# A change to a kernel

A Trainium2 kernel in raw Bass. Each change is traced through the code before it is run; then its result is given, and at the end why.

## The inputs

The reference program's inputs, by name, type and shape:

~~~text
x: float32 [6250, 256]
src: int32 [200000]
dst: int32 [200000]
edge_weight: float32 [200000]
L0_gnn_W: float32 [256, 256]
L0_mix_Wq: float32 [256, 256]
L0_mix_Wkv: float32 [512, 256]
L0_mix_Wproj: float32 [256, 256]
L0_mix_bproj: float32 [256]
L0_ffn_W_fx: float32 [256, 512]
L0_ffn_b_fx: float32 [512]
L0_ffn_W_x: float32 [256, 512]
L0_ffn_b_x: float32 [512]
L0_ffn_W_slice: float32 [64, 64]
L0_ffn_b_slice: float32 [64]
L0_ffn_W_q: float32 [64, 64]
L0_ffn_W_k: float32 [64, 64]
L0_ffn_W_v: float32 [64, 64]
L0_ffn_W_out: float32 [512, 256]
L0_ffn_b_out: float32 [256]
L0_ffn_temperature: float32 [1, 8, 1, 1]
L1_gnn_c1_w1: float32 [256, 256]
L1_gnn_c1_b1: float32 [256]
L1_gnn_c1_w2: float32 [256, 256]
L1_gnn_c1_b2: float32 [256]
L1_gnn_c1_g: float32 [256]
L1_gnn_c1_b: float32 [256]
L1_gnn_bn1_g: float32 [256]
L1_gnn_bn1_b: float32 [256]
L1_gnn_c2_w1: float32 [256, 256]
L1_gnn_c2_b1: float32 [256]
L1_gnn_c2_w2: float32 [256, 256]
L1_gnn_c2_b2: float32 [256]
L1_gnn_c2_g: float32 [256]
L1_gnn_c2_b: float32 [256]
L1_gnn_bn2_g: float32 [256]
L1_gnn_bn2_b: float32 [256]
L1_mix_wq: float32 [256, 256]
L1_mix_wk: float32 [256, 256]
L1_mix_wv: float32 [256, 256]
L1_mix_wo: float32 [256, 256]
L1_mix_bo: float32 [256]
L1_mix_ln_k_g: float32 [64]
L1_mix_ln_k_b: float32 [64]
L1_mix_ln_v_g: float32 [64]
L1_mix_ln_v_b: float32 [64]
L1_ffn_gamma: float32 [256]
L1_ffn_beta: float32 [256]
L1_ffn_Wr: float32 [256, 8]
L1_ffn_br: float32 [8]
L1_ffn_W1: float32 [8, 256, 512]
L1_ffn_b1: float32 [8, 512]
L1_ffn_W2: float32 [8, 512, 256]
L1_ffn_b2: float32 [8, 256]
~~~

## The kernel

This version passes the check below. Parts that the changes do not touch are left out, as marked.

~~~python
import concourse.bass as bass
from concourse import mybir
from contextlib import ExitStack, contextmanager
F32 = mybir.dt.float32
I32 = mybir.dt.int32
I16 = mybir.dt.int16
BF16 = mybir.dt.bfloat16
ALU = mybir.AluOpType
ACT = mybir.ActivationFunctionType
AX = mybir.AxisListType
P = 128
NODES = 6250
EDGES = 200000
C = 256
KC = C // P
TILES = -(-NODES // P)
LAST = NODES - (TILES - 1) * P
PADDED = TILES * P
# ... lines 19 to 25 stand in the diff
SUB_EDGES = 104
# ... lines 27 to 33 stand in the diff
VIRTUAL = 4 * SLOTS
DENSE_FROM = HYBRID_TRIPS * 4 * P * SUB
EPS = 1e-5
HEADS0, HD0 = 8, 32
SLICES, SH = 64, 8
HEADS1, HD1 = 4, 64
EXPERTS, HID = 8, 512
FT = HID // P
SLOT_TILES = (2 * PADDED + EXPERTS * (P - 1)) // P
# ... lines 43 to 48 left out
def start_at_two(engine, *sems):
    for s in sems:
        engine.sem_inc(s, 2)
# ... lines 52 to 55 left out
def carry(engine, k):
    engine.sem_inc(k.carried, 1)
# ... lines 58 to 138 left out
def stage(nc):
    sems = []
    with ExitStack() as ctx:
        def sem(name):
            sems.append(ctx.enter_context(nc.semaphore(name)))
            return sems[-1]
        sb = lambda name, shape, dt=F32: ctx.enter_context(nc.sbuf_tensor(name, shape, dt))
# ... lines 146 to 156 left out
def nodes(k, t, tiles=1):
    return k.sums_t[:, :, t * P:(t + tiles) * P] if isinstance(t, int) else k.sums_t[:, :, bass.ds(t * P, tiles * P)]
def setup_stage(nc, k):
    DC = CHUNKS * SUB
    E = SUB_EDGES
    with stage(nc) as (sb, pb, sem):
        dst = sb("dst", [P, GROUPS * SUB], I32)
        part = sb("part", [P, 2, GROUPS * SUB], I32)
        low = sb("low", [P, GROUPS * SUB], BF16)
        high = sb("high", [P, GROUPS * SUB], BF16)
        count_b = sb("count_b", [P, P, 16], BF16)
        low_hot = [sb(f"low_hot{u}", [P, P, 16], BF16) for u in range(2)]
# ... lines 169 to 196 left out
        s_part, s_lh, s_node, s_spans, s_turned, s_step, s_bounds, s_moved = (sem(n) for n in (
            "parts_int", "parts_ready", "nodes_ready", "spans_ready", "spans_turned", "bound_steps", "bounds_ready", "bounds_moved"))
        s_hot, s_free, s_deg, s_degs, s_r, s_half = (sem(n) for n in ("hot_ready", "hot_free", "deg_ready", "deg_copied", "root_ready", "half_ready"))
# ... lines 200 to 202 left out
        with nc.Block() as block:
            @block.sync
            def _(sp):
# ... lines 206 to 218 left out
                sp.dma_start(k.dense_code, code[0:E, :]).then_inc(s_stored, 16)
# ... lines 220 to 225 left out
            def _(pool):
# ... lines 227 to 231 left out
                for j in range(SUB):
                    nc.gpsimd.memset(offs[:, j:j + 1], float(OFFS[j])).then_inc(s_offs, 1)
# ... lines 234 to 250 left out
            def _(dve):
# ... lines 252 to 255 left out
                nc.vector.tensor_copy(low[:, :], part[:, 0, :]).then_inc(s_lh, 1)
# ... lines 257 to 276 left out
                for e, op in enumerate((ALU.min, ALU.max, ALU.max, ALU.min, ALU.min, ALU.max)):
                    valid = P if e < 3 else E
                    first = (e % 3) * P
                    nc.vector.tensor_reduce(spans_t[:, e:e + 1], turned[e // 3][0:CHUNKS, first:first + valid], AX.X, op).then_inc(s_step, 1)
# ... lines 281 to 284 left out
                nc.vector.tensor_scalar(late_t[:, 1:2], late_t[:, 0:1], float(WINDOW), None, ALU.is_ge).then_inc(s_step, 1)
                nc.vector.scalar_tensor_tensor(late_t[:, 3:4], late_t[:, 2:3], -3.0 * SLOT_W, spans_t[:, 3:4], ALU.mult, ALU.add).then_inc(s_step, 1)
                nc.vector.tensor_scalar(spans_t[:, 2:3], spans_t[:, 2:3], float(MARGIN + 1), None, ALU.add).then_inc(s_step, 1)
                dve.wait_ge(s_step, 11)
                nc.vector.tensor_scalar(bounds_i[:, 0, 0:1], spans_t[:, 0:1], float(MARGIN), None, ALU.add).then_inc(s_bounds, 1)
                nc.vector.tensor_scalar(bounds_i[:, 0, 1:2], spans_t[:, 0:1], float(MARGIN + WINDOW - OFFS[-1]), None, ALU.add).then_inc(s_bounds, 1)
                nc.vector.tensor_tensor(bounds_i[:, 0, 2:3], spans_t[:, 2:3], late_t[:, 1:2], ALU.mult).then_inc(s_bounds, 1)
                nc.vector.tensor_scalar(bounds_i[:, 1, 0:1], spans_t[:, 3:4], float(MARGIN), None, ALU.add).then_inc(s_bounds, 1)
                nc.vector.tensor_scalar(bounds_i[:, 1, 1:2], late_t[:, 3:4], float(MARGIN + SLOT_W), None, ALU.add).then_inc(s_bounds, 1)
                nc.vector.tensor_scalar(bounds_i[:, 1, 2:3], spans_t[:, 5:6], float(MARGIN + 1), None, ALU.add).then_inc(s_bounds, 1)
                dve.wait_ge(s_lh, 2)
                dve.wait_ge(s_iota, 1)
                with dve.Fori(0, TRIPS) as i:
                    for u in range(2):
# ... lines 299 to 302 left out
                        nc.vector.tensor_tensor(high_hot[u][:, :, :], count_b[:, 0:TILES, :],
                                                high[:, cols].unsqueeze(1).to_broadcast([P, TILES, 16]),
                                                ALU.is_equal).then_inc(s_hot, 1)
# ... lines 306 to 308 left out
                nc.vector.tensor_scalar(bound_f[:, :, :, 0], bound_i[:, :, :, 0], float(-MARGIN), None, ALU.add).then_inc(s_code, 1)
                nc.vector.tensor_scalar(bound_f[:, :, :, 1], bound_i[:, :, :, 1], float(SLOT_W // 2 - MARGIN), None, ALU.add).then_inc(s_code, 1)
# ... lines 311 to 317 left out
                nc.vector.tensor_scalar(inside[:, 0, :], within[:, 0, :], float(WINDOW), None, ALU.is_lt).then_inc(s_code, 1)
# ... lines 319 to 357 left out
            def _(pe):
                pe.sem_inc(s_free, 2)
# ... lines 360 to 365 left out
                with pe.Fori(0, TRIPS) as i:
                    for u in range(2):
                        pe.wait_ge(s_hot, 2 * i + u + 1)
# ... lines 369 to 374 left out
def steps_of(i, size, more=0):
    return slice(size * i + more, size * (i + 1) + more) if isinstance(i, int) else bass.ds(size * i + more, size)
class Gather:
    def __init__(self, nc, k, name, weighted, turn, sb, pb, sem):
        self.nc, self.k, self.weighted, self.turn = nc, k, weighted, turn
# ... lines 380 to 387 left out
        self.s_turn, self.s_equal, self.s_hot, self.s_total, self.s_by_node, self.s_turned, self.s_added = (sem(f"{name}_{n}") for n in (
# ... lines 389 to 397 left out
    def gather(self, pool):
        nc, k = self.nc, self.k
        with pool.Fori(0, HYBRID_TRIPS) as i:
            for b in range(2):
                pool.wait_ge(self.s_edge[b], 32 * i + 32)
                for j in range(2):
                    pool.wait_ge(self.s_free[j], 2 * i + b + 2)
                    pool.sem_inc(self.s_turn, 1)
# ... lines 406 to 410 left out
    def make_hot(self, dve, i, n):
        nc, b, j = self.nc, n // 2, n % 2
        mine = slice(SUB * j, SUB * (j + 1))
        shape = [P, SUB, WINDOW]
        hot = self.hot[:, j, :, :]
        if j == 0:
            dve.wait_ge(self.s_edge[b], 32 * i + 32)
        if not isinstance(i, int) or 4 * i + n > 0:
            dve.wait_ge(self.s_total, 4 * i + n)
        equal = nc.vector.tensor_tensor(hot, self.k.window_id[:, :].unsqueeze(1).to_broadcast(shape), self.within[b][:, mine].unsqueeze(2).to_broadcast(shape),
                                        ALU.is_equal)
        if self.weighted:
            equal.then_inc(self.s_equal, 1)
            dve.wait_ge(self.s_equal, 4 * i + n + 1)
            weight = self.edge[b][:, 2, mine].bitcast(F32).unsqueeze(2).to_broadcast(shape)
            equal = nc.vector.tensor_tensor(hot, hot, weight, ALU.mult)
        equal.then_inc(self.s_hot, 1)
    def first_node(self, dve, c):
        return dve.value_load(self.k.bounds[0:1, steps_of(3 * c, 1)], min_val=MARGIN, max_val=MARGIN + PADDED)
    def add(self, dve, i, n, count):
# ... lines 431 to 434 left out
        out = k.sums_all[:, :, bass.ds(first, WINDOW)]
        nc.vector.tensor_tensor(out, out, self.total[j][:, C:C + KC * WINDOW].rearrange("p (a n) -> p a n", a=KC), ALU.add).then_inc(self.s_added, 1)
    def copy_total(self, act, i, n):
        j = n % 2
        act.wait_ge(self.s_total, 4 * i + n + 2)
        act.sem_inc(self.s_free[j], 1)
        act.wait_ge(self.s_turned, 4 * i + n + 1)
        self.nc.scalar.activation(self.by_node[j][:, :], self.total[j][0:WINDOW, 0:C], ACT.Copy).then_inc(self.s_by_node, 1)
    def start_tensor(self, pe):
        pe.sem_inc(self.s_total, 1)
        pe.sem_inc(self.s_turned, 2)
        for j in range(2):
            pe.sem_inc(self.s_free[j], 2)
    def multiply(self, pe, i, n):
        b, j = n // 2, n % 2
        pe.wait_ge(self.s_hot, 4 * i + n + 1)
        pe.wait_ge(self.k.s_rows[j], 256 * (self.turn * HYBRID_TRIPS + i) + 128 * b + 128)
        for m in range(SUB):
            last = self.nc.tensor.matmul(self.total[j][0:WINDOW, 0:C], self.hot[:, j, m, :], self.rows[:, j, m, :], start=(m == 0), stop=(m == SUB - 1))
        last.then_inc(self.s_total, 1)
    def turn_total(self, pe, i, n):
# ... lines 456 to 458 left out
        for a in range(KC):
            last = self.nc.tensor.transpose(self.total[j][:, C + a * WINDOW:C + (a + 1) * WINDOW], self.by_node[j][:, a * P:(a + 1) * P], self.k.ident[0:WINDOW, 0:WINDOW])
        last.then_inc(self.s_turned, 1)
class Dense:
    def __init__(self, nc, k, name, weighted, s_added, sb, pb, sem):
        self.nc, self.k, self.weighted, self.s_added = nc, k, weighted, s_added
        E = SUB_EDGES
        spare = k.x[:, :, :].rearrange("p t c -> p (t c)")
        place = [0]
        def cut(n):
# ... lines 469 to 488 stand in the diff
        sp.wait_ge(self.s_hot, 4 * s + 1)
        mine = steps_of(s, 4 * SUB)
        sp.dma_start(self.code[:, :], k.dense_code[:, mine]).then_inc(self.s_meta, 16)
        sp.dma_start(self.low[:, :], k.late_dram[1, 0:SUB_EDGES, steps_of(s, 4 * SUB, CHUNKS * SUB)]).then_inc(self.s_meta, 16)
        if self.weighted:
            sp.dma_start(self.weight[:, :].bitcast(I32), k.ins["dense_edges"][0:SUB_EDGES, 2, mine]).then_inc(self.s_meta, 16)
    def start_vector(self, dve):
        dve.sem_inc(self.s_hot, 1)
    def split_weights(self, dve, s):
        nc = self.nc
        for r in range(3):
            rest = self.weight if r == 0 else self.rest[r - 1]
            nc.vector.tensor_copy(self.piece[r][:, :], rest[:, :]).then_inc(self.s_piece, 1)
            if r < 2:
                dve.wait_ge(self.s_piece, 5 * s + 2 * r + 1)
# ... lines 504 to 525 stand in the diff
        first = dve.value_load(k.bounds[0:1, steps_of(3 * (4 * s + c + CHUNKS), 1)], min_val=MARGIN, max_val=MARGIN + PADDED)
        if c == 0:
            dve.wait_ge(self.s_turned, s + 1)
        dve.wait_ge(self.s_added, count + 1)
        out = k.sums_all[:, :, bass.ds(first, SLOTS)]
        more = self.out[:, C:C + KC * VIRTUAL].rearrange("p (a v) -> p a v", a=KC)[:, :, c * SLOTS:(c + 1) * SLOTS]
# ... lines 532 to 538 stand in the diff
    def copy_by_slot(self, act, s):
# ... lines 540 to 550 stand in the diff
            fill_bank(self.nc, self.bank[b], b, self.code_hot[u], self.heavy[u] if self.weighted else [self.low_hot[u]]).then_inc(self.s_bank, 1)
    def multiply(self, pe, s, first, last):
        if first == 0:
            pe.wait_ge(self.s_block, 12 * s + 15)
            if not isinstance(s, int) or s > 0:
                pe.wait_ge(self.s_added, 8 * s + 1)
        for t in range(first, last):
            product = self.nc.tensor.matmul(self.out[0:VIRTUAL, 0:C], self.block[:, t, :], self.k.rows[:, t, :], start=(t == 0), stop=(t == TILES - 1))
        if last == TILES:
            product.then_inc(self.s_out, 1)
    def turn(self, pe, s):
        pe.wait_ge(self.s_by_slot, s + 1)
# ... lines 563 to 566 left out
def fill_bank(nc, bank, b, code_hot, low_hots):
    subs = Dense.BANKS[b]
    for n, j in enumerate(subs):
        low, high = max(OFFS[j], b * SLOT_W), min(OFFS[j] + SLOT_W, (b + 1) * SLOT_W)
        for r, low_hot in enumerate(low_hots):
            last = nc.tensor.matmul(bank[:, (low - b * SLOT_W) * TILES:(high - b * SLOT_W) * TILES], low_hot[:, :, j],
                                    code_hot[:, j, (low - OFFS[j]) * TILES:(high - OFFS[j]) * TILES],
                                    start=(n == 0 and r == 0), stop=(n == len(subs) - 1 and r == len(low_hots) - 1), skip_group_check=True)
    return last
class Late:
    def __init__(self, nc, k, name, g, d, sem):
        self.nc, self.k, self.name, self.g, self.d = nc, k, name, g, d
        spare = k.x[:, :, :].rearrange("p t c -> p (t c)")
        place = [0]
        def cut(n):
            place[0] += n
            return spare[:, place[0] - n:place[0]]
        n = 2 * CHUNKS * SUB
        self.left, self.low, self.weight = (cut(n) for f in range(3))
        self.block = cut(TILES * SLOTS).rearrange("p (t v) -> p t v", v=SLOTS)
        self.code_hot = cut(CODES * SUB).rearrange("p (j c) -> p j c", j=SUB)
        self.low_hot = cut(P * SUB).rearrange("p (c j) -> p c j", j=SUB)
        self.by_slot = cut(C)[0:SLOTS]
        self.code = cut(SUB)
        self.s_load, self.s_v, self.s_p = (sem(f"{name}_late_{n}") for n in ("loaded", "vector", "tensor"))
    def load(self, sp):
# ... lines 593 to 596 left out
        sp.dma_start(self.low, k.late_dram[1]).then_inc(self.s_load, 16)
# ... lines 598 to 620 left out
    def vector(self, dve, added):
        nc, k, d = self.nc, self.k, self.d
        def body(w, c, values):
# ... lines 624 to 626 left out
            nc.vector.tensor_tensor(self.low_hot, k.low_id[:, :, :], self.low[:, mine].unsqueeze(1).to_broadcast([P, P, SUB]), ALU.is_equal).then_inc(self.s_v, 1)
            dve.wait_ge(self.s_v, v + 1)
            if d.weighted:
                nc.vector.tensor_tensor(self.low_hot, self.low_hot, self.weight[:, mine].unsqueeze(1).to_broadcast([P, P, SUB]), ALU.mult).then_inc(self.s_v, 1)
            else:
                dve.sem_inc(self.s_v, 1)
            nc.vector.tensor_scalar(self.left[:, mine], self.left[:, mine], float(-CODES), None, ALU.add).then_inc(self.s_v, 1)
            nc.vector.tensor_tensor(self.code_hot, k.code_id[:, :].unsqueeze(1).to_broadcast([P, SUB, CODES]), self.code.unsqueeze(2).to_broadcast([P, SUB, CODES]),
                                    ALU.is_equal).then_inc(self.s_v, 1)
# ... lines 636 to 647 left out
            dve.sem_inc(self.s_v, 1)
# ... lines 649 to 669 left out
def hybrid_stage(nc, k, name, weighted, turn, sb, pb, sem, work):
    g = Gather(nc, k, name, weighted, turn, sb, pb, sem)
    d = Dense(nc, k, name, weighted, g.s_added, sb, pb, sem)
# ... lines 673 to 681 left out
    def of_tile(tiles, n, do, *args):
        if n < len(tiles):
            do(*args, *tiles[n])
    with nc.Block() as block:
        @block.sync
        def _(sp):
            g.load_edges(sp, 0, 0)
            d.load_codes(sp, 0)
            work.load(sp, 0, 0, P)
            g.load_edges(sp, 0, 1)
            def body(i, tiles, more):
                if more:
                    d.load_codes(sp, i + 1)
                of_tile(tiles, 1, work.load, sp)
                if more:
                    g.load_edges(sp, i + 1, 0)
                if len(tiles) == 2:
                    work.load(sp, 2 * i + 2, 0, P)
                if more:
# ... lines 701 to 707 left out
        def _(dve):
            nc.vector.memset(k.sums_all[:, :, :], 0.0).then_inc(g.s_added, 1)
            d.start_vector(dve)
            g.make_hot(dve, 0, 0)
            g.make_hot(dve, 0, 1)
            for c in range(4):
                d.make_hot(dve, 0, c)
            def body(i, tiles, more):
                g.add(dve, i, 0, 8 * i)
# ... lines 717 to 722 stand in the diff
                of_tile(tiles, 0, work.vector, dve, 3)
                g.add(dve, i, 2, 8 * i + 2)
# ... lines 725 to 739 stand in the diff
        @block.scalar
        def _(act):
            for c in range(4):
                d.copy_block(act, 0, c)
            def body(i, tiles, more):
                g.copy_total(act, i, 0)
                of_tile(tiles, 0, work.scalar, act, 0)
                of_tile(tiles, 0, work.scalar, act, 1)
                g.copy_total(act, i, 1)
                of_tile(tiles, 0, work.scalar, act, 2)
                g.copy_total(act, i, 2)
                of_tile(tiles, 1, work.scalar, act, 0)
                d.copy_by_slot(act, i)
                of_tile(tiles, 0, work.scalar, act, 3)
                of_tile(tiles, 1, work.scalar, act, 1)
                if more:
                    d.copy_block(act, i + 1, 0)
                g.copy_total(act, i, 3)
                if more:
                    d.copy_block(act, i + 1, 1)
                of_tile(tiles, 1, work.scalar, act, 2)
                if more:
                    d.copy_block(act, i + 1, 2)
                    d.copy_block(act, i + 1, 3)
                of_tile(tiles, 1, work.scalar, act, 3)
            iterations(act, body)
            work.end_scalar(act)
        @block.tensor
        def _(pe):
            g.start_tensor(pe)
            d.start_tensor(pe)
            work.start_tensor(pe)
            for c in range(4):
                d.build(pe, 0, c)
            def body(i, tiles, more):
                g.multiply(pe, i, 0)
                of_tile(tiles, 0, work.tensor, pe, 0)
                d.multiply(pe, i, cuts[0], cuts[1])
                g.turn_total(pe, i, 0)
                of_tile(tiles, 0, work.tensor, pe, 1)
# ... lines 780 to 799 left out
                of_tile(tiles, 1, work.tensor, pe, 2)
                if more:
                    d.build(pe, i + 1, 2)
                of_tile(tiles, 1, work.tensor, pe, 3)
                if more:
# ... lines 805 to 809 left out
def residents(nc, k, ctx):
    sb = lambda name, shape, dt=F32: ctx.enter_context(nc.sbuf_tensor(name, shape, dt))
    k.carried = ctx.enter_context(nc.semaphore("carried_waits"))
    k.s_rows = [ctx.enter_context(nc.semaphore(f"rows_gathered{j}")) for j in range(2)]
    k.x = sb("x", [P, TILES, C])
    k.bounds = sb("bounds", [1, 6 * CHUNKS], I32)
    k.late_next = sb("late_next", [1, 2 * CHUNKS + 2], I32)
    k.window_id = sb("window_id", [P, WINDOW])
    k.low_id = sb("low_id", [P, P, SUB], BF16)
    k.code_id = sb("code_id", [P, CODES], BF16)
# ... lines 820 to 832 left out
    k.bn_scale = sb("bn_scale", [P, KC])
    k.bn_shift = sb("bn_shift", [P, KC])
    k.gate = sb("gate", [P, TILES, 2])
    k.slot = sb("slot", [P, TILES, 2], I32)
    k.expert_of = sb("expert_of", [P, SLOT_TILES], I32)
    k.s_scattered = ctx.enter_context(nc.semaphore("rows_scattered"))
    k.s_returned = [ctx.enter_context(nc.semaphore(f"rows_returned{u}")) for u in range(2)]
    k.s_stored = [ctx.enter_context(nc.semaphore(f"expert_rows_stored{u}")) for u in range(2)]
# ... lines 841 to 848 stand in the diff
    k.soft = wide[:, 0:TILES * 2 * C].rearrange("p (t c) -> p t c", c=2 * C)
def row_stats(nc, k, t):
    return nc.vector.bn_stats(at(k.raw, t), at(k.x, t))
def row_moments(nc, dve, k, s_step):
    done = [0]
    def step(instruction):
        instruction.then_inc(s_step, 1)
        done[0] += 1
# ... lines 857 to 883 left out
def keys_stage(nc, k):
    with stage(nc) as (sb, pb, sem):
# ... lines 886 to 903 left out
        s_xn, s_turned, s_xt, s_row, s_kv, s_neg, s_exp, s_val, s_key, s_sum = (sem(f"ky_{n}") for n in (
            "rows_ready", "rows_turned", "turned_copied", "table_row", "kv_ready", "negative_ready",
            "exp_ready", "value_copied", "key_ready", "context_added"))
        with nc.Block() as block:
            @block.sync
            def _(sp):
# ... lines 910 to 912 left out
                for u in range(2):
                    sp.sem_inc(s_kept[u], 16)
# ... lines 915 to 966 left out
            def _(pe):
# ... lines 968 to 996 left out
                pe.sem_inc(s_done, 1)
# ... lines 998 to 1001 left out
class Attention0:
    def __init__(self, nc, k, sb, pb, sem):
        self.nc, self.k = nc, k
        spare = k.slices[:, :, :].rearrange("p q c -> p (q c)")
# ... lines 1006 to 1024 left out
        (self.s_turned, self.s_t, self.s_q, self.s_neg, self.s_exp, self.s_phi, self.s_prod, self.s_den_sum, self.s_max, self.s_den, self.s_qn,
         self.s_qt, self.s_qnt, self.s_out, self.s_x, self.s_bias) = (sem(f"at_{n}") for n in (
# ... lines 1027 to 1035 left out
    def start_tensor(self, pe):
        for s in (self.s_turned, self.s_t, self.s_q, self.s_phi, self.s_qt, self.s_qnt, self.s_out, self.s_x):
            pe.sem_inc(s, 1)
        for s in self.s_stored:
            pe.sem_inc(s, 16)
# ... lines 1041 to 1046 left out
    def scalar(self, act, step, t, u, rows):
# ... lines 1048 to 1055 left out
        if step == 2:
            act.wait_ge(self.s_qt, t + 2)
            act.wait_ge(self.s_out, t + 1)
# ... lines 1059 to 1065 left out
    def vector(self, dve, step, t, u, rows):
# ... lines 1067 to 1085 left out
        if step == 3:
            dve.wait_ge(self.s_x_in[u], 8 * (t - u) + 16)
            dve.wait_ge(self.s_out, t + 2)
# ... lines 1089 to 1091 left out
    def tensor(self, pe, step, t, u, rows):
# ... lines 1093 to 1111 left out
        if step == 3:
# ... lines 1113 to 1116 left out
            last.then_inc(self.s_out, 1)
# ... lines 1118 to 1120 left out
def first_update_stage(nc, k):
    PART = 7
    with stage(nc) as (sb, pb, sem):
# ... lines 1124 to 1128 left out
        s_agg, s_out, s_x, s_stats, s_step, s_rstd = (
            sem(f"fu_{n}") for n in ("sums_copied", "out_ready", "x_updated", "stats_ready", "moment_steps", "rstd"))
        with nc.Block() as block:
# ... lines 1132 to 1168 left out
            def _(pe):
                start_at_two(pe, s_out)
                pe.wait_ge(s_w, 16)
                def head(t, u, i):
# ... lines 1173 to 1176 left out
                    last.then_inc(s_out, 1)
# ... lines 1178 to 1229 left out
def slices_stage(nc, k, token, logits):
    with stage(nc) as (sb, pb, sem):
# ... lines 1232 to 1240 left out
        s_one, s_xn, s_turned, s_xt, s_lg, s_biased, s_top, s_off, s_exp, s_sum, s_inv, s_soft, s_kept, s_tok, s_xk = (sem(f"sw_{n}") for n in (
            "ones_set", "rows_ready", "rows_turned", "turned_copied", "logits_ready", "bias_added", "maximum_ready", "maximum_subtracted",
            "exp_ready", "exp_summed", "sum_inverted", "softmax_ready", "softmax_kept", "tokens_added", "rows_copied"))
        by_head = lambda ap: ap.rearrange("p (h g) -> p h g", h=SH)
        wide = lambda ap: ap.unsqueeze(2).to_broadcast([P, SH, SLICES])
        with nc.Block() as block:
# ... lines 1247 to 1256 left out
            def _(dve):
# ... lines 1258 to 1264 left out
                def logits_less_maximum(t, u):
# ... lines 1266 to 1272 left out
                    nc.vector.tensor_tensor(by_head(logit[u][:, :]), by_head(logit[u][:, :]), wide(top[u][:, :]), ALU.subtract).then_inc(s_off, 1)
                def tail(t, u, rows):
# ... lines 1275 to 1281 left out
                    nc.vector.tensor_tensor(by_head(soft[u][:, :]), by_head(exp[u][:, :]), wide(den[u][:, 1, :]), ALU.mult).then_inc(s_soft, 1)
# ... lines 1283 to 1442 left out
def second_update_stage(nc, k):
    with stage(nc) as (sb, pb, sem):
# ... lines 1445 to 1450 left out
        s_soft, s_turned, s_copied, s_out, s_add, s_x, s_stats, s_step, s_rstd = (sem(f"su_{n}") for n in (
            "softmax_copied", "softmax_turned", "turned_copied", "out_ready", "out_added", "x_updated", "stats_ready", "moment_steps", "rstd"))
        with nc.Block() as block:
# ... lines 1454 to 1496 left out
            def _(pe):
# ... lines 1498 to 1504 left out
                def tail(t, u, rows):
# ... lines 1506 to 1509 left out
                    last.then_inc(s_out, 1)
                pipelined(pe, head, tail)
class Keys1:
# ... lines 1513 to 1525 left out
        self.s_turned, self.s_t, self.s_ps, self.s_bn, self.s_mv, self.s_eps, self.s_mid, self.s_root, self.s_rs, self.s_kv, self.s_sum = (sem(f"la_{n}") for n in (
            "row_turned", "turned_copied", "kv_products", "bn_ready", "variance_ready", "eps_added", "mean_subtracted", "root_ready",
            "scale_ready", "kv_ready", "product_added"))
# ... lines 1529 to 1536 left out
    def start_tensor(self, pe):
        for s in (self.s_turned, self.s_t, self.s_ps, self.s_mid, self.s_sum):
            pe.sem_inc(s, 1)
# ... lines 1540 to 1553 left out
    def vector(self, dve, step, t, u, rows):
        nc, kv, kv_ps, bn, mv, rs = self.nc, self.kv, self.kv_ps, self.bn, self.mv, self.rs
        by_head = lambda ap: ap.rearrange("p (h d) -> p h d", d=HD1)
        over = lambda ap: ap.unsqueeze(2).to_broadcast([P, 8, HD1])
        if step == 1:
            dve.wait_ge(self.s_ps, t + 2)
            for h in range(8):
                last = nc.vector.bn_stats(bn[:, h, :], kv_ps[:, HD1 * h:HD1 * (h + 1)])
            last.then_inc(self.s_bn, 1)
            dve.wait_ge(self.s_bn, t + 1)
            carry(dve, self.k)
            for h in range(8):
                last = nc.vector.bn_aggr(mv[:, h, :], bn[:, h, :])
            last.then_inc(self.s_mv, 1)
            dve.wait_ge(self.s_mv, t + 1)
# ... lines 1569 to 1575 stand in the diff
            dve.wait_ge(self.s_mid, t + 2)
            nc.vector.tensor_tensor(by_head(kv[:, :]), by_head(kv[:, :]), over(rs[:, 2, :]), ALU.mult).then_inc(self.s_kv, 1)
    def tensor(self, pe, step, t, u, rows):
        nc, k, kv, product = self.nc, self.k, self.kv, self.product
        if step == 0:
            pe.wait_ge(self.s_rows[u], 8 * (t - u) + 16)
            pe.wait_ge(self.s_mid, t + 1)
            for a in range(KC):
# ... lines 1584 to 1604 left out
def table1_stage(nc, k):
    with stage(nc) as (sb, pb, sem):
# ... lines 1607 to 1616 left out
        s_xn, s_turned, s_xt, s_h, s_pre, s_row = (sem(f"ta_{n}") for n in (
            "rows_ready", "rows_turned", "turned_copied", "products_ready", "bias_added", "table_row"))
        with nc.Block() as block:
            @block.sync
            def _(sp):
                sp.dma_start(w[:, :, :], k.ins["L1_gnn_c1_w1"].rearrange("(k p) n -> p k n", p=P)).then_inc(s_w, 16)
                sp.dma_start(b1[:, :], k.ins["L1_gnn_c1_b1"].partition_broadcast(P)).then_inc(s_w, 16)
                for u in range(2):
                    sp.sem_inc(s_kept[u], 16)
# ... lines 1626 to 1677 left out
def attention_matrix(nc, k, product, banks):
    spare = k.x[:, :, :].rearrange("p t c -> p (t c)")
    place = [0]
    def cut(n):
        place[0] += n
        return spare[:, place[0] - n:place[0]]
# ... lines 1684 to 1782 left out
def convolve_stage(nc, k, name, w2_in, b2_in, gamma1, beta1, gamma2, beta2, scale, shift, last=False):
    CHUNK = 448
    CHUNKS = PADDED // CHUNK
    SHORT = NODES - (CHUNKS - 1) * CHUNK
    chunk = lambda c: k.sums_t[:, :, c * CHUNK:(c + 1) * CHUNK] if isinstance(c, int) else k.sums_t[:, :, bass.ds(c * CHUNK, CHUNK)]
    with stage(nc) as (sb, pb, sem):
# ... lines 1789 to 1795 left out
        s_out, s_h, s_stats = (sem(f"{name}_{n}") for n in ("out_ready", "h_ready", "stats_ready"))
        with nc.Block() as block:
# ... lines 1798 to 1827 left out
            def _(pe):
                start_at_two(pe, s_out)
                pe.wait_ge(s_w, 32)
                def head(c, u, i):
# ... lines 1832 to 1835 left out
                    last.then_inc(s_out, 1)
# ... lines 1837 to 1854 left out
def table2_stage(nc, k, scale, shift):
    with stage(nc) as (sb, pb, sem):
# ... lines 1857 to 1862 left out
        s_w, s_h, s_out, s_pre, s_row = (sem(f"tb_{n}") for n in ("weights_loaded", "h_ready", "out_ready", "bias_added", "table_row"))
        with nc.Block() as block:
# ... lines 1865 to 1894 left out
            def _(pe):
                start_at_two(pe, s_out)
                pe.wait_ge(s_w, 32)
                def head(t, u, i):
# ... lines 1899 to 1902 left out
                    last.then_inc(s_out, 1)
                pipelined(pe, head, no_tail)
class Mix1:
    def __init__(self, nc, k, sb, pb, sem):
# ... lines 1907 to 1911 left out
        bank, spare = pb("as_bank"), pb("as_spare")
# ... lines 1913 to 1917 left out
        self.s_turned, self.s_t, self.s_out, self.s_x, self.s_bias = (sem(f"as_{n}") for n in (
# ... lines 1919 to 1924 left out
    def start_tensor(self, pe):
        for s in (self.s_turned, self.s_t, self.s_out, self.s_x):
            pe.sem_inc(s, 1)
        for s in self.s_stored:
            pe.sem_inc(s, 16)
# ... lines 1930 to 1935 left out
    def scalar(self, act, step, t, u, rows):
        nc = self.nc
        if step == 0:
            act.wait_ge(self.s_turned, t + 2)
            act.wait_ge(self.s_out, t + 1)
# ... lines 1941 to 1947 left out
    def vector(self, dve, step, t, u, rows):
        nc = self.nc
        if step == 1:
            dve.wait_ge(self.s_x_in[u], 8 * (t - u) + 16)
            dve.wait_ge(self.s_out, t + 2)
# ... lines 1953 to 1956 left out
    def tensor(self, pe, step, t, u, rows):
# ... lines 1958 to 1964 left out
        if step == 1:
# ... lines 1966 to 1969 left out
            last.then_inc(self.s_out, 1)
# ... lines 1971 to 1978 left out
        s_h, s_turned, s_res, s_relu, s_stats, s_step, s_rstd = (sem(f"tu_{n}") for n in (
            "h_ready", "turned", "residual_added", "relu_added", "stats_ready", "moment_steps", "rstd"))
# ... lines 1981 to 2022 left out
def router_stage(nc, k):
    E = EXPERTS
    with stage(nc) as (sb, pb, sem):
# ... lines 2026 to 2036 left out
        s_z, s_zg, s_xn, s_turned, s_xt, s_kept, s_lg, s_logit = (sem(f"ro_{n}") for n in (
            "z_ready", "scaled", "rows_ready", "rows_turned", "turned_copied", "turned_kept", "logits_ready", "bias_added"))
        with nc.Block() as block:
# ... lines 2040 to 2053 left out
            def _(dve):
# ... lines 2055 to 2066 left out
                def tail(t, u, rows):
                    ready(dve, s_lg, t)
                    nc.vector.tensor_tensor(at(logit, t), logits[u][:, 0:E], br[:, :], ALU.add).then_inc(s_logit, 1)
# ... lines 2070 to 2096 left out
def place_rows(nc, k, logit):
    E = EXPERTS
    wide3 = [P, TILES, E]
    with stage(nc) as (sb, pb, sem):
# ... lines 2101 to 2105 left out
        before = sb("pl_before", [P, P])
# ... lines 2107 to 2114 left out
        with nc.Block() as block:
            @block.vector
            def _(dve):
# ... lines 2118 to 2159 left out
                step(nc.vector.tensor_tensor(pos[:, :, :], pos[:, :, :], earlier[:, 0:TILES * E].rearrange("p (t e) -> p t e", e=E), ALU.add))
                step(nc.vector.tensor_tensor(pos[:, :, :], pos[:, :, :], base[:, 1, :].unsqueeze(1).to_broadcast(wide3), ALU.add))
                for r in range(2):
                    step(nc.vector.tensor_scalar(mask[:, :, :], rank[:, :, :], float(r), None, ALU.is_equal))
# ... lines 2164 to 2171 left out
                for e in range(1, E):
# ... lines 2173 to 2179 left out
            def _(pool):
                nc.gpsimd.memset(before[:, :], 0.0).then_inc(s_c, 1)
# ... lines 2182 to 2184 left out
                nc.gpsimd.affine_select(out=before[:, :], in_=before[:, :], compare_op=ALU.is_ge, fill=1.0, base=0,
                                        pattern=[[-1, P]], channel_multiplier=1).then_inc(s_c, 1)
            @block.tensor
            def _(pe):
                pe.wait_ge(s_m, 1)
                pe.wait_ge(s_c, 3)
                for bank, weights in ((earlier, before), (in_tile, k.ones)):
                    nc.tensor.matmul(bank[:, 0:TILES * E], weights[:, :], mask[:, :, :].rearrange("p t e -> p (t e)"),
                                     start=True, stop=True).then_inc(s_p, 1)
def experts_stage(nc, k):
    with stage(nc) as (sb, pb, sem):
        place = [0]
        def cut(n):
            place[0] += n
            return k.wide[:, place[0] - n:place[0]]
        w1 = cut(EXPERTS * KC * HID).rearrange("p (e k n) -> p e k n", e=EXPERTS, k=KC)
        b1 = cut(EXPERTS * HID).rearrange("p (e n) -> p e n", e=EXPERTS)
# ... lines 2202 to 2208 stand in the diff
def scatter_stage(nc, k, w1, w2, b1, s_w):
    with nc.Block() as block:
        @block.sync
        def _(sp):
            for e in range(EXPERTS):
                sp.dma_start(w1[:, e], k.ins["L1_ffn_W1"][e].rearrange("(k p) n -> p k n", p=P)).then_inc(s_w, 16)
                sp.dma_start(b1[:, e], k.ins["L1_ffn_b1"][e].partition_broadcast(P)).then_inc(s_w, 16)
                sp.dma_start(w2[:, e], k.ins["L1_ffn_W2"][e].rearrange("(k p) n -> p k n", p=P)).then_inc(s_w, 16)
# ... lines 2217 to 2223 left out
def multiply_stage(nc, k, cut, w1, w2, b1, b2, s_w):
    with stage(nc) as (sb, pb, sem):
        rows = [cut(C) for u in range(2)]
        rows_t = [cut(C).rearrange("p (a n) -> p a n", a=KC) for u in range(2)]
        pre = [cut(HID) for u in range(2)]
        hid = [cut(HID) for u in range(2)]
        hid_t = [cut(HID).rearrange("p (f n) -> p f n", f=FT) for u in range(2)]
        y = [cut(C) for u in range(2)]
# ... lines 2232 to 2237 left out
        s_turned, s_rows_t, s_up, s_pre, s_hid, s_ht, s_hid_t, s_down, s_y, s_done = (sem(f"ex_{n}") for n in (
            "rows_turned", "turned_copied", "up_ready", "bias_added", "hidden_ready", "hidden_turned", "hidden_copied", "down_ready", "y_ready", "y_stored"))
# ... lines 2240 to 2243 left out
        with nc.Block() as block:
# ... lines 2245 to 2253 left out
            def _(pool):
                start_at_two(pool, s_done)
                with pool.Fori(0, SLOT_TILES // 2) as i:
                    for u in range(2):
# ... lines 2258 to 2261 left out
                        pool.sem_inc(s_done, 1)
# ... lines 2263 to 2331 left out
def return_stage(nc, k):
    ROUND = 7
    ROUNDS = TILES // ROUND
    with stage(nc) as (sb, pb, sem):
# ... lines 2336 to 2341 left out
        s_out = [sem(f"rt_stored{u}") for u in range(2)]
# ... lines 2343 to 2350 left out
        with nc.Block() as block:
# ... lines 2352 to 2365 left out
            def _(act):
                act.sem_inc(s_both, 2 * ROUND)
# ... lines 2368 to 2372 left out
            def _(dve):
                def add(r, u, i):
# ... lines 2375 to 2378 left out
                    dve.wait_ge(s_out[u], 16 * i + 16)
# ... lines 2380 to 2391 left out
            def _(sp):
                for u in range(2):
                    sp.sem_inc(s_out[u], 16)
                def store(r, u, i):
                    sp.wait_ge(s_both, ROUND * r + 3 * ROUND)
                    if isinstance(r, int):
                        first, whole = r * ROUND * P, (TILES - 1) * P
                        sp.dma_start(k.out[first:whole, :].rearrange("(t p) c -> p t c", p=P), both[u][:, 0:ROUND - 1, :]).then_inc(s_out[u], 16)
                        sp.dma_start(k.out[whole:NODES, :], both[u][0:LAST, ROUND - 1, :]).then_inc(s_out[u], 16)
                    else:
                        sp.dma_start(k.out[bass.ds(r * ROUND * P, ROUND * P), :].rearrange("(t p) c -> p t c", p=P), both[u][:, :, :]).then_inc(s_out[u], 16)
                rounds(sp, store)
                sp.wait_ge(s_out[0], 16 + 16 * (ROUNDS // 2 + 2))
                sp.wait_ge(s_out[1], 16 + 16 * (ROUNDS // 2))
# ... lines 2406 to 2412 left out
def gps_two_layers(nc, ins, out):
# ... lines 2414 to 2426 left out
    with ExitStack() as ctx:
        residents(nc, k, ctx)
        setup_stage(nc, k)
        wide_residents(nc, k, ctx)
# ... lines 2431 to 2434 left out
        with ExitStack() as ffn:
            k.w_slice = ffn.enter_context(nc.sbuf_tensor("w_slice", [P, KC, 2 * C], F32))
            k.b_slice = ffn.enter_context(nc.sbuf_tensor("b_slice", [P, 2 * C], F32))
# ... lines 2438 to 2449 left out
def kernel(**inputs):
    import numpy as np
    import concourse.bacc as bacc
    from concourse.bass_utils import run_bass_kernel_spmd as run
    i = {n: np.asarray(a) for n, a in inputs.items()}
    def by_column(a, fill):
        flat = np.full(GROUPS * SUB * P, fill, a.dtype)
        flat[:EDGES] = a
        return flat.reshape(GROUPS * SUB, P)
    def twice(w):
        m = np.zeros((P, P), w.dtype)
        m[:64, :64] = w
        m[64:, 64:] = w
        return m
    def blocks(n):
        return np.kron(np.eye(P // n, dtype=np.float32), np.ones((n, n), np.float32))
    src, dst, weight = (by_column(a, f) for a, f in ((i["src"], 0), (i["dst"], PADDED - 1), (i["edge_weight"], 0)))
# ... lines 2467 to 2476 stand in the diff
    x = np.zeros((PADDED, C), i["x"].dtype)
    x[:NODES] = i["x"]
    channels = lambda a: a.reshape(KC, P).T
    arrays = {
        "x_in": x, "edges": edges.transpose(0, 3, 1, 2), "dst_cols": dst.T, "gather_edges": gather, "dense_edges": dense, "blocks32": blocks(32), "blocks64": blocks(64),
        "L0_mix_WqT": i["L0_mix_Wq"].T, "L0_mix_WkvT": i["L0_mix_Wkv"].T, "L0_mix_WprojT": i["L0_mix_Wproj"].T,
        "L0_ffn_W_xT": i["L0_ffn_W_x"].T, "L0_ffn_b_x4": i["L0_ffn_b_x"].reshape(4, P).T, "pair_slice": twice(i["L0_ffn_W_slice"]),
        "b_slice8": np.tile(i["L0_ffn_b_slice"], SH), "pair_qkv": np.stack([twice(i["L0_ffn_W_" + n]) for n in "qkv"]),
        "temperature": i["L0_ffn_temperature"].reshape(-1),
        "bn_rows": np.stack([channels(i["L1_gnn_" + n]) for n in ("c1_b2", "c1_g", "c1_b", "bn1_g", "bn1_b", "c2_b2", "c2_g", "c2_b", "bn2_g", "bn2_b")]),
        "L1_mix_wkvT": np.concatenate([i["L1_mix_wk"].T, i["L1_mix_wv"].T], 1), "L1_mix_woT": i["L1_mix_wo"].T,
        "key_g2": np.tile(i["L1_mix_ln_k_g"], 2), "key_b2": np.tile(i["L1_mix_ln_k_b"], 2),
        "val_gb2": np.stack([np.tile(i["L1_mix_ln_v_g"], 2), np.tile(i["L1_mix_ln_v_b"], 2)], 1),
    }
    arrays = {n: np.ascontiguousarray(arrays.get(n, i.get(n))) for n in _INS}
    nc = bacc.Bacc("TRN2", target_bir_lowering=False, num_devices=1)
    ins = {n: nc.dram_tensor(f"in_{n}", a.shape, mybir.dt.from_np(a.dtype), kind="ExternalInput").ap() for n, a in arrays.items()}
    out = nc.dram_tensor("out", (NODES, C), F32, kind="ExternalOutput").ap()
# ... lines 2495 to 2497 left out
~~~

## The check

Each version is built for the chip and then run in the instruction-level simulator with its race detector on. The run must end, and the outputs must be finite and agree with the reference within bounds. A version can fail by a data race, a semaphore race, a deadlock, NaN or inf, wrong values, a read of memory that it has not written, or a refusal by the build. The simulator fills memory that was never written with NaN and refuses most reads of bytes that still belong to an earlier tile.

## Change 1, to the kernel above

~~~diff
--- before.py
+++ after.py
@@ -19,7 +19,7 @@
 SUB = 8
 TRIPS = -(-EDGES // (P * SUB * 4))
 GROUPS = 4 * TRIPS
-WINDOW = 64
+WINDOW = 32
 MARGIN = 32
 HYBRID_TRIPS = 27
 SUPERS = 27
@@ -27,7 +27,7 @@
 CHUNKS = 4 * SUPERS
 SLOT_W = 10
 SLOTS = 3 * SLOT_W
-OFFS = (0, 0, 3, 6, 10, 13, 17, 20)
+OFFS = (0, 0, 1, 5, 10, 11, 15, 20)
 CODES = SLOT_W * TILES
 CENTRE = CODES // 2
 NO_CODE = CENTRE + 5
@@ -469,20 +469,24 @@
             place[0] += n
             return spare[:, place[0] - n:place[0]]
         self.block = cut(TILES * VIRTUAL).rearrange("p (t v) -> p t v", v=VIRTUAL)
-        self.code_hot = [cut(CODES * SUB // 2).bitcast(BF16).rearrange("p (j c) -> p j c", j=SUB)[0:E] for u in range(2)]
-        self.low_hot = [cut(P * SUB // 2).bitcast(BF16).rearrange("p (c j) -> p c j", j=SUB)[0:E] for u in range(2)]
+        self.uses, self.before = ((0, 1, 0, 1), (-2, -1, 0, 1)) if weighted else ((0, 1, 2, 0), (-1, -3, -2, 0))
+        self.code_hot = [cut(CODES * SUB // 2).bitcast(BF16).rearrange("p (j c) -> p j c", j=SUB)[0:E] for u in range(max(self.uses) + 1)]
         self.by_slot = cut(C)[0:VIRTUAL]
+        by_sub = lambda: cut(P * SUB // 2).bitcast(BF16).rearrange("p (c j) -> p c j", j=SUB)[0:E]
+        self.low_hot = [by_sub() if weighted else sb(f"{name}_low_hot{u}", [E, P, SUB], BF16)[:, :, :] for u in range(max(self.uses) + 1)]
         self.code = sb(f"{name}_code", [E, 4 * SUB])
         self.low = sb(f"{name}_low", [E, 4 * SUB])
+        self.low_b = sb(f"{name}_low_b", [E, 4 * SUB], BF16)
         self.weight = sb(f"{name}_weight", [E, 4 * SUB]) if weighted else None
         if weighted:
             self.rest = [sb(f"{name}_rest{r}", [E, 4 * SUB]) for r in range(2)]
             self.piece = [sb(f"{name}_piece{r}", [E, 4 * SUB], BF16) for r in range(3)]
-            self.heavy = [[sb(f"{name}_heavy{u}{r}", [E, P, SUB], BF16) for r in range(3)] for u in range(2)]
+            self.heavy = [[by_sub() if r == 0 else sb(f"{name}_heavy{u}{r}", [E, P, SUB], BF16)[:, :, :] for r in range(3)] for u in range(2)]
         self.bank = [pb(f"{name}_bank{b}") for b in range(3)]
         self.out = pb(f"{name}_dense")
-        self.s_meta, self.s_low, self.s_piece, self.s_hot, self.s_bank, self.s_block, self.s_out, self.s_by_slot, self.s_turned = (sem(f"{name}_{n}") for n in (
-            "codes_loaded", "low_ready", "pieces_ready", "dense_hot", "bank_built", "block_copied", "dense_out", "by_slot_copied", "by_slot_turned"))
+        self.s_meta, self.s_low_b, self.s_low, self.s_piece, self.s_hot, self.s_bank, self.s_block, self.s_out, self.s_by_slot, self.s_turned = (sem(f"{name}_{n}") for n in (
+            "codes_loaded", "low_rounded", "low_ready", "pieces_ready", "dense_hot", "bank_built", "block_copied", "dense_out", "by_slot_copied", "by_slot_turned"))
+    FIRST_BANK = 9
     META = 3
     def load_codes(self, sp, s):
         k = self.k
@@ -504,22 +508,25 @@
                 nc.vector.tensor_tensor(self.rest[r][:, :], rest[:, :], self.piece[r][:, :], ALU.subtract).then_inc(self.s_piece, 1)
                 dve.wait_ge(self.s_piece, 5 * s + 2 * r + 2)
     def make_hot(self, dve, s, c):
-        nc, u, E = self.nc, c % 2, SUB_EDGES
+        nc, u, E = self.nc, self.uses[c], SUB_EDGES
         if c == 0:
             dve.wait_ge(self.s_meta, 16 * (3 if self.weighted else 2) * (s + 1))
+            nc.vector.tensor_copy(self.low_b[:, :], self.low[:, :]).then_inc(self.s_low_b, 1)
+            dve.wait_ge(self.s_low_b, s + 1)
             if self.weighted:
                 self.split_weights(dve, s)
-        dve.wait_ge(self.s_bank, 12 * s + 3 * c + 1)
+        dve.wait_ge(self.s_bank, 12 * s + 3 * self.before[c] + 3 + self.FIRST_BANK)
+        low_hot = self.low_hot[u]
         mine = slice(c * SUB, (c + 1) * SUB)
         over = lambda buf: buf[:, mine].unsqueeze(1).to_broadcast([E, P, SUB])
-        nc.vector.tensor_tensor(self.low_hot[u], self.k.low_id[0:E], over(self.low), ALU.is_equal).then_inc(self.s_low, 1)
+        nc.vector.tensor_tensor(low_hot, self.k.low_id[0:E], over(self.low_b), ALU.is_equal).then_inc(self.s_low, 1)
         for j in range(SUB):
             last = nc.vector.tensor_scalar(self.code_hot[u][:, j, :], self.k.code_id[0:E, :], self.code[:, c * SUB + j:c * SUB + j + 1], None, ALU.is_equal)
         if self.weighted:
             dve.wait_ge(self.s_low, 4 * s + c + 1)
             dve.wait_ge(self.s_piece, 5 * s + 5)
             for r in range(3):
-                last = nc.vector.tensor_tensor(self.heavy[u][r][:, :, :], self.low_hot[u], over(self.piece[r]), ALU.mult)
+                last = nc.vector.tensor_tensor(self.heavy[u][r], low_hot, over(self.piece[r]), ALU.mult)
         last.then_inc(self.s_hot, 1)
     def add(self, dve, s, c, count):
         k = self.k
@@ -532,7 +539,7 @@
         self.nc.vector.tensor_tensor(out, out, more, ALU.add).then_inc(self.s_added, 1)
     def copy_block(self, act, s, c):
         for b in range(3):
-            act.wait_ge(self.s_bank, 12 * s + 3 * c + b + 5)
+            act.wait_ge(self.s_bank, 12 * s + 3 * c + b + 1 + self.FIRST_BANK)
             first = c * SLOTS + b * SLOT_W
             self.nc.scalar.activation(self.block[:, :, first:first + SLOT_W], self.bank[b][:, 0:CODES].rearrange("p (v t) -> p t v", t=TILES),
                                       ACT.Copy).then_inc(self.s_block, 1)
@@ -540,11 +547,11 @@
         act.wait_ge(self.s_out, s + 1)
         self.nc.scalar.activation(self.by_slot, self.out[0:VIRTUAL, 0:C], ACT.Copy).then_inc(self.s_by_slot, 1)
     def start_tensor(self, pe):
-        pe.sem_inc(self.s_bank, 4)
+        pe.sem_inc(self.s_bank, self.FIRST_BANK)
         pe.sem_inc(self.s_block, 3)
     BANKS = ((0, 1, 2, 3), (4, 2, 3, 5, 6), (7, 5, 6))
     def build(self, pe, s, c):
-        u = c % 2
+        u = self.uses[c]
         pe.wait_ge(self.s_hot, 4 * s + c + 2)
         for b in range(3):
             pe.wait_ge(self.s_block, 12 * s + 3 * c + b + 1)
@@ -717,6 +724,7 @@
                 g.make_hot(dve, i, 2)
                 of_tile(tiles, 0, work.vector, dve, 1)
                 g.add(dve, i, 1, 8 * i + 1)
+                of_tile(tiles, 0, work.vector, dve, 2)
                 g.make_hot(dve, i, 3)
                 if more:
                     d.make_hot(dve, i + 1, 0)
@@ -725,15 +733,19 @@
                 if more:
                     g.make_hot(dve, i + 1, 0)
                     d.make_hot(dve, i + 1, 1)
+                    if not weighted:
+                        d.make_hot(dve, i + 1, 2)
                 of_tile(tiles, 1, work.vector, dve, 1)
+                if more:
+                    d.make_hot(dve, i + 1, 2 if weighted else 3)
+                of_tile(tiles, 1, work.vector, dve, 2)
                 for c in range(4):
                     d.add(dve, i, c, 8 * i + 3 + c)
-                if more:
-                    d.make_hot(dve, i + 1, 2)
                 g.add(dve, i, 3, 8 * i + 7)
                 if more:
                     g.make_hot(dve, i + 1, 1)
-                    d.make_hot(dve, i + 1, 3)
+                    if weighted:
+                        d.make_hot(dve, i + 1, 3)
                 of_tile(tiles, 1, work.vector, dve, 3)
             iterations(dve, body)
             late.vector(dve, 8 * SUPERS)
@@ -841,8 +853,8 @@
     k.mix1 = k.mix0
     k.s_back = [ctx.enter_context(nc.semaphore(f"rows_back{r}")) for r in range(TILES // BACK)]
 def wide_residents(nc, k, ctx):
-    k.wide = wide = ctx.enter_context(nc.sbuf_tensor("wide", [P, TILES * 2 * C + KC * (MARGIN + WINDOW)], F32))
-    n = KC * (MARGIN + PADDED + WINDOW)
+    k.wide = wide = ctx.enter_context(nc.sbuf_tensor("wide", [P, TILES * 2 * C + KC * (MARGIN + 64)], F32))
+    n = KC * (MARGIN + PADDED + 64)
     k.sums_all = wide[:, 0:n].rearrange("p (a n) -> p a n", a=KC)
     k.sums_t = k.sums_all[:, :, MARGIN:]
     k.rows = wide[:, n:n + TILES * C].rearrange("p (t c) -> p t c", c=C)
@@ -1569,7 +1581,7 @@
             nc.vector.tensor_scalar(rs[:, 0, :], mv[:, :, 1], EPS, None, ALU.add).then_inc(self.s_eps, 1)
             dve.wait_ge(self.s_sum, t + 1)
             nc.vector.tensor_tensor(by_head(kv[:, :]), by_head(kv_ps[:, :]), over(mv[:, :, 0]), ALU.subtract).then_inc(self.s_mid, 1)
-        if step == 3:
+        if step == 2:
             dve.wait_ge(self.s_root, t + 1)
             nc.vector.reciprocal(rs[:, 2, :], rs[:, 1, :]).then_inc(self.s_rs, 1)
             dve.wait_ge(self.s_rs, t + 1)
@@ -2202,7 +2214,7 @@
         w2 = sb("ex_w2", [P, EXPERTS, FT, C])
         s_w = sem("ex_weights_loaded")
         scatter_stage(nc, k, w1, w2, b1, s_w)
-        place[0] = KC * (MARGIN + PADDED + WINDOW)
+        place[0] = KC * (MARGIN + PADDED + 64)
         b2 = cut(EXPERTS * C).rearrange("p (e n) -> p e n", e=EXPERTS)
         multiply_stage(nc, k, cut, w1, w2, b1, b2, s_w)
         return_stage(nc, k)
@@ -2467,10 +2479,11 @@
     edges = np.stack([a.view(np.int32).reshape(2 * TRIPS, 16, P) for a in (src, dst, weight)], 1)[:2 * HYBRID_TRIPS]
     gather = np.stack([a.view(np.int32)[:CHUNKS * SUB].T for a in (src, dst, weight)], 1)
     dense = np.zeros((P, 3, CHUNKS * SUB), np.int32)
-    dense[:, 1, :] = NODES
+    spare = NODES + np.arange(CHUNKS * SUB * SUB_EDGES - EDGES + DENSE_FROM, dtype=np.int32) // 32
     dense[SUB_EDGES:, 1, :] = 1 << 20
     for f, a in enumerate((i["src"], i["dst"], i["edge_weight"])):
         a = np.ascontiguousarray(a[DENSE_FROM:]).view(np.int32)
+        a = np.concatenate([a, spare if f == 1 else 0 * spare])
         flat = dense[:SUB_EDGES, f, :].T.reshape(-1)
         flat[:len(a)] = a
         dense[:SUB_EDGES, f, :] = flat.reshape(CHUNKS * SUB, SUB_EDGES).T
~~~

### Trace

1. The hunks, in order.
   - `WINDOW` goes from 64 to 32: the Gather one-hot, `window_id`, the total banks, the gather late bounds.
   - `OFFS` becomes `(0, 0, 1, 5, 10, 11, 15, 20)`: dense codes and `fill_bank` columns.
   - `Dense.__init__`: `uses`/`before`, two or three `code_hot`, `by_slot` moved, `low_hot` partly in its own SBUF, new `low_b`, `heavy[u][0]` in spare, new semaphore `s_low_b`, `FIRST_BANK = 9`.
   - `make_hot`, `copy_block`, `start_tensor`, `build`: new buffer index and `s_bank` counts.
   - Vector order in `hybrid_stage`: `work.vector` step 2 is called, and dense hots 2 and 3 move earlier.
   - `wide` and `place[0]`: the literal 64 keeps the old size.
   - `Keys1.vector`: step 3 becomes step 2.
   - Host: 448 padding edges get spread destinations.

2. Spare region. `k.x` has 49*256 = 12544 fp32 per partition. The block is 49*120 = 5880, and each `code_hot` is 490*8/2 = 1960. Unweighted: 5880 + 3*1960 = 11760, plus `by_slot` 256 = 12016. Weighted: 5880 + 3920 + 256 = 10056, plus two `low_hot` of 512 = 11080, plus two `heavy[u][0]` = 12104. Both fit. No cut overlaps another, because `place` only advances.

3. Does Late overlap live Dense bytes? Late's cuts are 3*1728 = 5184, block to 6654, `code_hot` to 10574, `low_hot` to 11598, `by_slot` to 11854 (256), `code` to 11862. The DMA-loaded part, 0 to 5184, still lies inside the dense block, as before. Late's vector buffers now meet dense `low_hot`, `heavy`, `by_slot` and the third `code_hot`. Late starts on Vector after `d.add(26, ...)`, which waited `s_turned`. The Trainium skill (TensorE: Matmul & The Clock Gate) states that matmuls complete in program order, so the last builds and the last turn, all earlier on Tensor, are finished. Closed for Vector writes. Vector's `by_slot` write in Late follows Late's own tensor results.

4. SBUF growth, unweighted: three `low_hot` of 2048 B and `low_b` of 64 B, less 2048 B from `hot` and 128 B from `window_id`, about +4 KiB. Weighted shrinks by the moved `heavy` pair. The old weighted stage carried 12288 B of `heavy` that the unweighted one never had. The total cannot be formed from the printed lines.

5. `s_bank` reuse. After chunk (s, c) the count is 9 + 12s + 3c + 3. The wait is `12 * s + 3 * self.before[c] + 3 + 9`.
   - Weighted: c=0 waits 12s+6, and the old user (s-1, 2) ends at 9+12(s-1)+9 = 12s+6. c=1 waits 12s+9, (s-1, 3) ends there. c=2 waits 12s+12, (s, 0) ends there. c=3 waits 12s+15, (s, 1) ends there.
   - Unweighted, `uses` (0,1,2,0): c=0 waits 12s+9, (s-1, 3). c=1 waits 12s+3, (s-1, 1). c=2 waits 12s+6, (s-1, 2). c=3 waits 12s+12, (s, 0).
   For s=0 the waits 6, 9, 3 are met by the initial 9. All exact. `build` uses the same `uses[c]`, so reader and writer agree.

6. `copy_block`: the old threshold 12s+3c+b+5 with initial 4 is one above the seed plus prior builds. The new 12s+3c+b+1+9 is the same relation. Bank reuse through `s_block` is unchanged.

7. `low_b`: is it read before it is written, or overwritten early? `tensor_copy` waits `s_meta`, increments `s_low_b`, and `dve.wait_ge(self.s_low_b, s + 1)` stands before the first read. That wait is needed, since the Trainium skill (VectorE: DVE Perf Modes) says the DRAIN does not make a same-engine read-after-write safe. The next overwrite follows all four reads in Vector's strict FIFO, and `load_codes` waits `s_hot` at 4s+1, meaning all hots of s-1 are complete. Values 0 to 127 are exact in bf16.

8. `low_hot` and `heavy` are now APs: `[:, :, :]` or a sliced cut. `low_hot[:, :, j]` in `fill_bank` and `self.heavy[u][r]` both work. Every vector operand starts at partition 0.

9. `OFFS` against `BANKS`. The ranges are j0 and j1 [0,10), j2 [1,11), j3 [5,15), j4 [10,20), j5 [11,21), j6 [15,25), j7 [20,30). Bank 0 takes 0,1,2,3; bank 1 takes 4,2,3,5,6; bank 2 takes 7,5,6. Exactly the ranges that intersect. The first member of each (j0, j4, j7) covers the full bank, so `start` writes all 490 columns before partial ones accumulate. j2 in bank 1 is 49 columns, not empty. Closed.

10. Do edges outside the windows get lost? Dense column j holds 104 edges, about 3.25 nodes when sorted, so j2 sits near 6.5 to 9.75 inside [1,11). Stragglers go to Late. Below-window ones start at span-3*10+10 = -20; with OFFS 20, j7 begins at node 0, its lowest possible. Gather: 1024 edges span about 32 nodes, so many chunks now exceed the window. Late starts at `MARGIN + WINDOW - OFFS[-1]`, node 12; j7 then covers from 32, and every smaller offset starts at or below 32. `late_t` and `inside` use `WINDOW` symbolically. The code shift per trip is `-CODES`, ten nodes, matching. More late work, not less coverage.

11. Bounds of `sums_all`: 32+6272+64 = 6368 columns. The padding reaches 6250 + 447//32 = 6263. A late start lies below 6263+1+32 = 6296, plus 30 gives at most 6325. Inside.

12. Host: 108*8*104 = 89856; the tail has 200000-110592 = 89408 edges; `spare` has 448. The concatenation fills `flat` exactly, all int32. Weight and source are zero. Nodes at or above `NODES` were already the padding target. Finite and discarded where `NODES` limits the rows.

13. `total[j]`: 256 + 2*32 = 320 columns of 512, transposes of 32 partitions with `ident[0:32, 0:32]`. `steps_of` and `bass.ds(first, WINDOW)` agree.

14. Vector order: can an earlier dense hot cause a cycle? Weighted hot (i+1, 2) and unweighted hot (i+1, 3) both need build (i+1, 0). That build needs hot (i+1, 0), issued before `g.add(i, 2)`, and bank copies of (i, 3), issued in the previous body. Scalar puts `copy_block(i+1, 0)` before `copy_total(i, 3)`, so Tensor must issue build 0 before it needs `s_by_node` of total 3, else the old order would hang. Tensor's lines 780 to 799, which place builds 0 and 1, are left out; Scalar's order bounds them. Weighted hot 3 needs build 1 and keeps its place after `g.add(i, 3)`.

15. Keys1 step 2: `s_root` comes from Scalar (lines left out). Were it in scalar step 3, tile 1's root would follow `copy_block(i+1, 3)`, whose build comes after `work.tensor` step 3, the likely consumer of `s_kv`; the old order would then have hung too. So step 2 or earlier is indicated. Tile 0's scalar 2 follows `copy_total(i, 1)`, which needs hot (i, 1), already issued before this body's vector 2. Tile 1's scalar 2 follows `copy_block(i+1, 1)`, which needs hot (i+1, 1), issued earlier. The added call precedes step 3 and follows step 1 for both tiles, so `s_mid` at t+2 is already issued. The printed Mix1 and Attention0 vector steps are 1 and 3, so they gain nothing from the new call.

16. Weighing. No fault is found in the printed lines. The remaining risks are a space total in the unweighted stage and a cycle through the unseen Tensor lines. The riskiest new access is the vector write of a reused `code_hot[0]` for unweighted chunk 3 while Tensor may still read chunk 0; the wait `12 * s + 3 * self.before[c] + 3 + self.FIRST_BANK`, 12s+12, closes it. The forecast is that the version passes.

Verdict before the run: it passes the check (chance of passing: 80 in 100).

### Result

The version passed the check.

## Why change 1 passed

A near version failed with a data race:

~~~text
RaceCondition: Single-core race (core 0)
WRITE(e1_low_hot0) without proper synchronization with prior op READ(e1_low_hot0) which is DVE instruction #3926, but this WRITE is only synchronized with DVE instructions through #3915.
Prior Instruction I-5717 : DVE TensorTensor out=[dt.bfloat16@e1_heavy02_set:[[1024, 104], [1, 1024]]] in=[dt.bfloat16@e1_low_hot0_set:[[1024, 104], [1, 1024]], dt.bfloat16@e1_piece2_set:[[32, 104], [0, 128], [1, 8]]] op=AluOpType.mult  update:S[e1_dense_hot]++1
[cut]
~~~

From that version to this one (the hunks that bear on the fault; 2 others are left out):

~~~diff
--- before.py
+++ after.py
@@ -473,5 +473,6 @@
         self.code_hot = [cut(CODES * SUB // 2).bitcast(BF16).rearrange("p (j c) -> p j c", j=SUB)[0:E] for u in range(max(self.uses) + 1)]
         self.by_slot = cut(C)[0:VIRTUAL]
-        self.low_hot = [sb(f"{name}_low_hot{u}", [E, P, SUB], BF16) for u in range(1 if weighted else 3)]
+        by_sub = lambda: cut(P * SUB // 2).bitcast(BF16).rearrange("p (c j) -> p c j", j=SUB)[0:E]
+        self.low_hot = [by_sub() if weighted else sb(f"{name}_low_hot{u}", [E, P, SUB], BF16)[:, :, :] for u in range(max(self.uses) + 1)]
         self.code = sb(f"{name}_code", [E, 4 * SUB])
         self.low = sb(f"{name}_low", [E, 4 * SUB])
@@ -516,8 +517,8 @@
                 self.split_weights(dve, s)
         dve.wait_ge(self.s_bank, 12 * s + 3 * self.before[c] + 3 + self.FIRST_BANK)
-        low_hot = self.low_hot[0 if self.weighted else u]
+        low_hot = self.low_hot[u]
         mine = slice(c * SUB, (c + 1) * SUB)
         over = lambda buf: buf[:, mine].unsqueeze(1).to_broadcast([E, P, SUB])
-        nc.vector.tensor_tensor(low_hot[:, :, :], self.k.low_id[0:E], over(self.low_b), ALU.is_equal).then_inc(self.s_low, 1)
+        nc.vector.tensor_tensor(low_hot, self.k.low_id[0:E], over(self.low_b), ALU.is_equal).then_inc(self.s_low, 1)
         for j in range(SUB):
             last = nc.vector.tensor_scalar(self.code_hot[u][:, j, :], self.k.code_id[0:E, :], self.code[:, c * SUB + j:c * SUB + j + 1], None, ALU.is_equal)
~~~

The easiest place to break is weighted `low_hot`, which only Vector reads, in the `heavy` multiplies. Each chunk overwrites a copy that an earlier chunk's multiplies read. Two things together keep this right: `low_hot = self.low_hot[u]`, and the wait `12 * s + 3 * self.before[c] + 3 + self.FIRST_BANK`. The wait names the previous user of index `u`, two chunks back. That chunk's build first waits `s_hot` at `4 * s + c + 2` (seed 1). The increment sits on the chunk's last multiply, so reaching the `s_bank` value proves that those reads have ended.

The near version used `self.low_hot[0 if self.weighted else u]`, one buffer for all weighted chunks, under the same two-back wait. The last reader was then the chunk just before, which that wait does not cover. Chunk 0 is still safe, because its `s_meta` wait follows a load that waited for all hots of the trip before. The message shows this: the prior read I-5717 multiplies `e1_low_hot0` by `e1_piece2` into `e1_heavy02` (`u` = 0, so chunk 0 or 2), and the write is synchronized only through #3915, not #3926. The writer is likely the next chunk's `is_equal`; the message does not print it.

The deciding rule comes from the message: the checker does not take Vector's program order as protection for a write after a read. Whether the near version would misread on a chip is not run.

The trace in hindsight. Step 5 decided it: its eight thresholds recount correctly. It stops at "`build` uses the same `uses[c]`" and never names the Vector reads of weighted `low_hot`, which the same wait closes. Step 16 names unweighted `code_hot[0]` as riskiest instead.

Step 7 is false in "follows all four reads in Vector's strict FIFO" as protection: the message shows that order alone is refused. The real chain is `s_hot` at 4(s+1)+1 = 4s+5, then the load, then `s_meta`.

Step 1's "dense hots 2 and 3 move earlier" is true only unweighted: weighted hot 3 keeps its place, as step 14 says. Step 15's "so they gain nothing" rests on left-out lines of `Attention0.vector`; its place for the root's Scalar step is a guess. Step 14 leans on left-out Tensor lines, step 4 on an unformed total. The pass settles the doubts of steps 4, 14 and 15 for build and simulator.

To carry over. When a change alters how many copies a scratch buffer has or which index picks one, check that the wait before each write names the last reader of that very copy, including readers on the writing engine itself.
